# A change to a kernel

A Trainium2 kernel in raw Bass. Each change is traced through the code before it is run; then its result is given, and at the end why.

## The inputs

From the reference program:

~~~python
kernel_name = 'mk_seq_postln_d2_jaxref_r8_e5ca85'
~~~

The reference program's inputs, by name, type and shape:

~~~text
L0_attn_x: float32 [4, 512, 256]
L0_ffn_w_up_q: int32 [1024, 256]
L0_ffn_w_up_scale: float32 [1024, 4]
L0_ffn_b_up: float32 [1024]
L0_ffn_w_up_lora_a: float32 [256, 16]
L0_ffn_w_up_lora_b: float32 [16, 1024]
L0_ffn_w_down_q: int32 [256, 1024]
L0_ffn_w_down_scale: float32 [256, 16]
L0_ffn_b_down: float32 [256]
L0_ffn_w_down_lora_a: float32 [1024, 16]
L0_ffn_w_down_lora_b: float32 [16, 256]
L1_attn_W_key: float32 [64, 256]
L1_attn_W_value: float32 [64, 256]
L1_attn_W_output: float32 [256, 64]
L1_attn_W_shift: float32 [256, 256]
L1_attn_gate: float32 [256]
L1_attn_time_decay: float32 [64]
L1_attn_time_first: float32 [64]
L1_attn_ln_gamma: float32 [256]
L1_attn_ln_beta: float32 [256]
L1_ffn_gate_w: float32 [256, 8]
L1_ffn_w1: float32 [8, 256, 128]
L1_ffn_b1: float32 [8, 128]
L1_ffn_w2: float32 [8, 128, 256]
L1_ffn_b2: float32 [8, 256]
L1_ffn_shared_w1: float32 [256, 256]
L1_ffn_shared_b1: float32 [256]
L1_ffn_shared_w2: float32 [256, 256]
L1_ffn_shared_b2: float32 [256]
~~~

## The kernel

This version passes the check below. Parts that the changes do not touch are left out, as marked.

~~~python
from contextlib import ExitStack
import concourse.bass as bass
from concourse import mybir
F32 = mybir.dt.float32
F32R = mybir.dt.float32r
I32 = mybir.dt.int32
ALU = mybir.AluOpType
ACT = mybir.ActivationFunctionType
AX = mybir.AxisListType
P = 128
EPS = 1e-5
BLOCK = 64
RING = 3
FILLER = -3.0e38
TAKEN = 3.0e38
LN_SUMS, LN_STATS, LN_AGGR, LN_DONE = 2, 6, 10, 14
def post_ln_kernel(nc, x, up_q, up_scale, b_up, up_a, up_b, dn_q, dn_scale, b_down, dn_a, dn_b,
                   w_key, w_value, w_output, w_shift, gate, time_decay, time_first, ln_gamma,
                   ln_beta, gate_w, w1, b1, w2, b2, sw1, sb1, sw2, sb2, out):
    B, T, D = x.shape
    H = up_q.shape[0]
    R = up_a.shape[1]
    S = w_key.shape[0]
    E = gate_w.shape[1]
    DT, TT, HT = D // P, T // P, H // P
    SHT = sw1.shape[1] // P
    NU = E + SHT
    assert (D, T, S, E, w1.shape[2], B) == (256, 512, 64, 8, P, 4)
    with ExitStack() as ctx:
        def sb(name, shape, dt=F32):
            return ctx.enter_context(nc.sbuf_tensor(name, shape, dt))
        def pair(name, shape):
            return sb(name + "_hi", shape, F32R), sb(name + "_lo", shape, F32R)
        def sem(name):
            return ctx.enter_context(nc.semaphore(name))
        def f32(ap):
            return ap.bitcast(F32)
        bank = {n: ctx.enter_context(nc.psum_tensor(n, [P, 512], F32))
# ... lines 39 to 43 left out
        def tok(banks, t):
            return banks[t // 2][:, (t % 2) * D:(t % 2 + 1) * D]
# ... lines 46 to 51 left out
        gw_hl = pair("gate_w", [P, DT, E])
        w1_hl = pair("w1_w", [P, E, DT, P])
        w2_hl = pair("w2_w", [P, E, D])
        sw1_hl = pair("sw1_w", [P, DT, SHT * P])
        sw2_hl = pair("sw2_w", [P, SHT, D])
        b2_hl = pair("b2_rows", [P, D])
# ... lines 58 to 63 left out
        stage_q = sb("stage_q", [P, HT * D + DT * H])
        stage_lora = sb("stage_lora", [P, 3 * H])
        stage_sw = sb("stage_sw", [P, 2 * T])
        def view(buf, at, *shape):
            n = shape[0] * (shape[1] if len(shape) > 1 else 1) * (shape[2] if len(shape) > 2 else 1)
            ap = buf[:, at:at + n]
            if len(shape) == 2:
                return ap.rearrange("p (a b) -> p a b", a=shape[0])
            if len(shape) == 3:
                return ap.rearrange("p (a b c) -> p a b c", a=shape[0], b=shape[1])
            return ap
        w1r = view(stage_moe, 0, E, DT, P)
        w2r = view(stage_moe, E * D, E, D)
        GB = 4
# ... lines 78 to 96 left out
        sw1r = view(stage_sw, 0, DT, SHT * P)
        sw2r = view(stage_sw, T, SHT, D)
# ... lines 99 to 110 left out
        gwr = sb("gwr", [P, DT, E])
        b2r = sb("b2r", [P, D])
# ... lines 113 to 119 left out
        xin = sb("xin", [P, TT, D])
        x_hl = pair("x_or_x2T", [P, TT * D])
        x2T_hl = [p[:].rearrange("p (t n) -> p t n", t=DT) for p in x_hl]
        x_hl = [p[:].rearrange("p (t n) -> p t n", t=TT) for p in x_hl]
# ... lines 124 to 151 left out
        ld_x = sem("ld_x")
# ... lines 153 to 161 left out
        fold_v = sem("fold_v")
# ... lines 163 to 172 left out
        l1_hi = sem("l1_hi")
        l1_lo = sem("l1_lo")
        wsplit = sem("wsplit")
        t_ps = {n: sem(f"ps_{n}") for n in ("xT", "x1T", "x2T", "zT", "x3T")}
        t_hi = {n: sem(f"hi_{n}") for n in t_ps}
        t_lo = {n: sem(f"lo_{n}") for n in t_ps}
        ln = {n: sem(f"ln{n}") for n in range(1, 6)}
        ln_eps = {n: sem(f"ln_eps{n}") for n in range(1, 6)}
        ln_r = {n: sem(f"ln_rstd{n}") for n in range(1, 6)}
        x_parts = sem("x_parts")
        energy_ps = sem("energy_ps")
        soft_v = sem("soft_v")
        soft_e = sem("soft_e")
        PT_ps = sem("PT_ps")
        PT_hi = sem("PT_hi")
        PT_lo = sem("PT_lo")
        attn_ps = sem("attn_ps")
        res1 = sem("res1")
        hid_ps = sem("hid_ps")
# ... lines 192 to 196 left out
        shift_ps = sem("shift_ps")
# ... lines 198 to 207 left out
        g_bc = sem("g_bc")
        mhid_ps = sem("mhid_ps")
        mhid_r = sem("mhid_r")
        mhid_g = sem("mhid_g")
        mhid_hi = sem("mhid_hi")
        mhid_lo = sem("mhid_lo")
        moe_ps = sem("moe_ps")
        LN_OF = {1: (attn_ps, Mb), 2: (ffn_ps, Db), 3: (shift_ps, Mb), 4: (out_ps, Mb),
                 5: (moe_ps, Db)}
        N_GATE, N_SOFT, N_KV = 21, 5, 3
        L0 = [("x_split",), ("xT",), ("energy",), ("softmax",), ("PT",), ("attn",),
              ("ln_stats", 1), ("ln_apply", 1), ("x1T",)]
        L1 = [("x2T",), ("shift",), ("ln_stats", 3), ("ln_apply", 3), ("zT",), ("kv",), ("wkv",),
              ("outp",), ("ln_stats", 4), ("ln_apply", 4), ("x3T",), ("logits",), ("gating",),
              ("gT",)]
        def units(b, up, down, n, before=(), after=()):
            res = [(up, b, k) for k in range(LAG)] + list(before)
            for k in range(n):
                res += ([(up, b, k + LAG)] if k + LAG < n else []) + [(down, b, k)]
            return res
        LAG = 2
        def dense(m, f):
            res = []
            if m is not None:
                res = units(m, "eup", "edown", NU, before=[("gbias", m)])
            if f is not None:
                rest = units(f, "up", "down", HT)
                if m is not None:
                    res[-2:] = [rest[0], res[-2], rest[1], res[-1]]
                    rest = rest[LAG:]
            if m is not None:
                res += [("ln_stats", m, 5), ("ln_apply", m, 5)]
            if f is not None:
                res += rest + [("ln_stats", f, 2), ("ln_apply", f, 2)]
            return res
        def of(b, steps):
            return [(s[0], b, *s[1:]) for s in steps]
        def woven(main, side, at):
            res = []
            for i, s in enumerate(main):
                res.append(s)
                res += [side[n] for n, a in enumerate(at) if a == i]
            return res
        PLAN = {
            "start": [("x_split", 0), ("xT", 0), ("energy", 0), ("fold_up", 0), ("softmax", 0), ("PT", 0),
                      ("attn", 0), ("ln_stats", 0, 1), ("fold_down", 0), ("ln_apply", 0, 1), ("x1T", 0),
                      ("fold_l1", 0)],
            "first": [0, 1, 3, 4, 5, 7, 9, 11, 16],
            "second": [0, 1, 2, 3, 4, 5, 6, 7, 9, 10, 11, 12, 14, 17],
            "L0": [0, 1, 2, 4, 6, 8, 10, 11, 13],
            "L1": [14, 15, 17, 18, 20, 24, 25, 27, 30, 31, 33, 34, 36, 38],
            "last": [0, 1, 3, 4, 6, 7, 8, 10, 12, 13, 15, 16, 18, 20],
            "moe": 12,
        }
        PROLOGUE = PLAN["start"] + woven(dense(None, 0), of(1, L0), PLAN["first"])
        PROLOGUE.insert(len(PLAN["start"]) + PLAN["moe"], ("fold_moe", 0))
        PROLOGUE += woven(dense(None, 1), of(0, L1), PLAN["second"])
        def middle(i):
            return woven(dense(i - 1, i + 1), of(i + 1, L0) + of(i, L1), PLAN["L0"] + PLAN["L1"])
        LAST = woven(dense(B - 2, None), of(B - 1, L1), PLAN["last"]) + dense(B - 1, None)
        def slot(b):
            return 1 if isinstance(b, int) and b == B - 1 else 0
        def run(eng, ops):
            for s in PROLOGUE:
                if s[0] in ops:
                    ops[s[0]](*s[1:])
            for i in range(1, B - 1):
                for s in middle(i):
                    if s[0] in ops:
                        ops[s[0]](*s[1:])
            for s in LAST:
                if s[0] in ops:
                    ops[s[0]](*s[1:])
        block = ctx.enter_context(nc.Block())
        @block.sync
        def _(sp):
            def load_x(b):
                sp.dma_start(xin[:], x[b].rearrange("(t p) d -> p t d", p=P)).then_inc(ld_x, 16)
            load_x(0)
            sp.dma_start(upq, up_q.rearrange("(k p) d -> p k d", p=P)).then_inc(ld_up, 16)
            sp.dma_start(ups[:], up_scale.rearrange("(k p) c -> p k c", p=P)).then_inc(ld_up, 16)
            sp.wait_ge(zeroed, 1)
            sp.dma_start(upa[:, :, 0:R], up_a.rearrange("(t p) r -> p t r", p=P)).then_inc(ld_up, 16)
            sp.dma_start(upb[0:R, :], up_b).then_inc(ld_up, 16)
            sp.dma_start(bup_c[:], b_up.rearrange("(k p) -> p k", p=P),
                         allow_slow_non_contiguous=True).then_inc(ld_up, 16)
            sp.dma_start(dnq, dn_q.rearrange("(t p) h -> p t h", p=P)).then_inc(ld_dn, 16)
            sp.dma_start(dns[:], dn_scale.rearrange("(t p) c -> p t c", p=P)).then_inc(ld_dn, 16)
            sp.dma_start(dna[:, :, 0:R], dn_a.rearrange("(k p) r -> p k r", p=P)).then_inc(ld_dn, 16)
            sp.dma_start(dnb[0:R, :], dn_b).then_inc(ld_dn, 16)
            sp.dma_start(w1r, w1.rearrange("e (t p) h -> p e t h", p=P)).then_inc(ld_moe, 16)
            sp.dma_start(w2r, w2.rearrange("e p d -> p e d")).then_inc(ld_moe, 16)
            sp.dma_start(sw1r, sw1.rearrange("(t p) h -> p t h", p=P)).then_inc(ld_moe, 16)
            sp.dma_start(sw2r, sw2.rearrange("(t p) d -> p t d", p=P)).then_inc(ld_moe, 16)
            sp.dma_start(b2r[1:1 + E, :], b2).then_inc(ld_moe, 16)
            sp.dma_start(b2r[1 + E:1 + 2 * E, :], b2).then_inc(ld_moe, 16)
            sp.dma_start(b2r[1 + 2 * E:2 + 2 * E, :], sb2.rearrange("(a d) -> a d", a=1)).then_inc(ld_moe, 16)
            sp.dma_start(b1_c[:, 0:E], b1.rearrange("e p -> p e"),
                         allow_slow_non_contiguous=True).then_inc(ld_moe, 16)
            sp.dma_start(b1_c[:, E:NU], sb1.rearrange("(k p) -> p k", p=P),
                         allow_slow_non_contiguous=True).then_inc(ld_moe, 16)
            sp.dma_start(gwr[:], gate_w.rearrange("(t p) e -> p t e", p=P)).then_inc(ld_moe, 16)
            sp.wait_ge(ln[1], LN_SUMS)
            load_x(1)
            def save(b):
                sp.wait_ge(ln[5], b * LN_DONE + LN_DONE)
                sp.dma_start(out[b].rearrange("(t p) d -> p t d", p=P), obuf[:]).then_inc(saved, 16)
            for i in range(1, B - 1):
                sp.wait_ge(ln[1], i * LN_DONE + LN_SUMS)
                sp.dma_start(xin[:], x.rearrange("b (t p) d -> b p t d", p=P)[bass.ds(i + 1, 1)].rearrange("a p t d -> (a p) t d")).then_inc(ld_x, 16)
                sp.wait_ge(ln[5], (i - 1) * LN_DONE + LN_DONE)
                sp.dma_start(out.rearrange("b (t p) d -> b p t d", p=P)[bass.ds(i - 1, 1)].rearrange("a p t d -> (a p) t d"), obuf[:]).then_inc(saved, 16)
            for b in (B - 2, B - 1):
                save(b)
            sp.wait_ge(saved, 16 * (B + 1))
        @block.gpsimd
        def _(pool):
            g = nc.gpsimd
            g.memset(ident[:], 0.0).then_inc(id_ready, 1)
            pool.wait_ge(id_ready, 1)
            g.affine_select(out=ident[:], in_=ident[:], compare_op=ALU.not_equal, fill=1.0, base=0,
                            pattern=[[-1, P]], channel_multiplier=1).then_inc(id_ready, 1)
            for zero in (upa, upb, dna, dnb, b2r[:]):
                op = g.memset(zero, 0.0)
            op.then_inc(zeroed, 1)
            g.memset(mhalf[:], -0.5).then_inc(const_ready, 1)
            g.memset(logit[:], FILLER).then_inc(const_ready, 1)
            def x_split(b):
                pool.wait_ge(ld_x, b * 16 + 16)
                if not (isinstance(b, int) and b < 2):
                    pool.wait_ge(shift_ps, (b - 2) * 2 + 2)
                g.tensor_copy(x_hl[0][:], xin[:]).then_inc(x_parts, 1)
                pool.wait_ge(x_parts, b * 2 + 1)
                g.tensor_tensor(x_hl[1][:], xin[:], f32(x_hl[0][:]), ALU.subtract).then_inc(x_parts, 1)
            def ln_stats(b, n):
                if n == 1:
                    pool.wait_ge(const_ready, 3)
                pool.wait_ge(ln[n], b * LN_DONE + LN_AGGR)
                g.tensor_scalar(veps[:], mv[n][:, :, 1], EPS, None, ALU.add).then_inc(ln_eps[n], 1)
                pool.wait_ge(ln_eps[n], b + 1)
                g.tensor_tensor(rstd[n][:], veps[:], mhalf[:], ALU.pow).then_inc(ln_r[n], 1)
            def bias_row(b):
                pool.wait_ge(ld_bc, 16 * 5)
                if isinstance(b, int) and b == 0:
                    pool.wait_ge(dn_lo, 4)
                else:
                    pool.wait_ge(ln[2], (b - 1) * LN_DONE + LN_SUMS)
                pool.wait_ge(ln[1], b * LN_DONE + LN_DONE)
                for t in range(TT):
                    op = g.tensor_tensor(x1res[:, t, :], x1[:, t, :], bdown_bc[:], ALU.add)
                    op.then_inc(res1, 1)
            def keep_row(b):
                pool.wait_ge(fold_a, 3)
                pool.wait_ge(fold_v, 8)
                pool.wait_ge(ln[2], b * LN_DONE + LN_DONE)
                for t in range(TT):
                    g.tensor_tensor(x2keep[:, t, :], x2[:, t, :], keep_bc[:], ALU.mult).then_inc(keep2, 1)
            def fold_moe(_):
                pool.wait_ge(ld_moe, 16 * 10)
                parts = [(gw_hl, gwr), (b2_hl, b2r), (w1_hl, w1r), (w2_hl, w2r), (sw1_hl, sw1r),
                         (sw2_hl, sw2r)]
                for n, (hl, raw) in enumerate(parts):
                    g.tensor_copy(hl[0][:], raw[:]).then_inc(wsplit, 1)
                    pool.wait_ge(wsplit, 2 * n + 1)
                    g.tensor_tensor(hl[1][:], raw[:], f32(hl[0][:]), ALU.subtract).then_inc(wsplit, 1)
            def fold_l1(_):
                pool.wait_ge(l1_ps, 2)
                g.memset(gA[:], 0.0).then_inc(const_ready, 1)
                pool.wait_ge(const_ready, 4)
                g.memset(gA[:, :, 1 + 2 * E:2 + 2 * E], 1.0).then_inc(const_ready, 1)
                g.memset(gB[:], 0.0).then_inc(const_ready, 1)
            def gT(b):
                pool.wait_ge(gT_sb, b * 3 + 1)
                for e in range(GB):
                    g.drain()
                    g.partition_broadcast(gbc[:, e, :], gAT[32 * e:32 * e + 1, :],
                                          channels=P).then_inc(g_bc, 1)
                g.drain()
            def eup(b, k):
                if k + GB < E:
                    pool.wait_ge(gT_sb, b * 3 + 2)
                    pool.wait_ge(mhid_g, b * E + k + 1)
                    g.drain()
                    g.partition_broadcast(gbc[:, k, :], gBT[32 * k:32 * k + 1, :],
                                          channels=P).then_inc(g_bc, 1)
                    g.drain()
            def ln_apply(b, n):
                if n == 1:
                    bias_row(b)
                if n == 2:
                    keep_row(b)
            run(pool, {"x_split": x_split, "ln_stats": ln_stats, "ln_apply": ln_apply, "gT": gT,
                       "eup": eup, "fold_moe": fold_moe, "fold_l1": fold_l1})
        @block.scalar
        def _(act):
            a = nc.scalar
            for dst, src in ((bdown_bc, b_down), (gate_bc, gate), (gamma_bc, ln_gamma),
                             (beta_bc, ln_beta)):
                act.dma_start(dst[:], src.rearrange("(a d) -> a d", a=1).to_broadcast((P, D))).then_inc(ld_bc, 16)
            act.dma_start(gate_c[:, 0:DT], gate.rearrange("(t p) -> p t", p=P),
                          allow_slow_non_contiguous=True).then_inc(ld_bc, 16)
            act.dma_start(shr[:], w_shift.rearrange("(t p) d -> p t d", p=P)).then_inc(ld_l1, 16)
            act.dma_start(kvr[0:S, :], w_value).then_inc(ld_l1, 16)
            act.dma_start(kvr[S:2 * S, :], w_key).then_inc(ld_l1, 16)
            act.dma_start(wor[:, :, 0:S], w_output.rearrange("(t p) s -> p t s", p=P)).then_inc(ld_l1, 16)
            act.dma_start(wor[:, :, S:2 * S], w_output.rearrange("(t p) s -> p t s", p=P)).then_inc(ld_l1, 16)
            act.dma_start(tdec[0:S, 0:1], time_decay.rearrange("(s a) -> s a", a=1)).then_inc(ld_l1, 16)
            act.dma_start(tdec[S:2 * S, 0:1], time_first.rearrange("(s a) -> s a", a=1)).then_inc(ld_l1, 16)
            def turned(name, hl, b):
                for t in range(DT):
                    act.wait_ge(t_ps[name], b * DT + t + 1)
                    a.activation(hl[0][:, t, :], Tb[t][:], ACT.Copy).then_inc(t_hi[name], 1)
            def softmax(b):
                act.wait_ge(soft_v, b * N_SOFT + 2)
                for i in range(DT):
                    a.activation(prob[:, i, :], Mb[0][:, i * D:(i + 1) * D], ACT.Exp, bias=nmx[:, i:i + 1],
                                 accum_out=esum[:, i:i + 1]).then_inc(soft_e, 1)
            def PT(b):
                act.wait_ge(PT_ps, b + 1)
                a.activation(PT_hl[0][:].rearrange("p t d -> p (t d)"), Mb[1][:], ACT.Copy).then_inc(PT_hi, 1)
            def fold_up(_):
                act.wait_ge(lora_t, 1)
                a.activation(upaT[:], Db[1][:, 0:D], ACT.Copy).then_inc(lora_sb, 1)
                for i in range(2):
                    act.wait_ge(lora_t, 2 + i)
                    a.activation(dnaT[:, i * 512:(i + 1) * 512], Ub[i][:], ACT.Copy).then_inc(lora_sb, 1)
                for n in range(4):
                    act.wait_ge(up_ps, n + 1)
                    a.activation(up_hl[0][:, n // 2, (n % 2) * 512:(n % 2 + 1) * 512], (Db + Ub)[n][:],
                                 ACT.Copy).then_inc(up_hi, 1)
            def fold_down(_):
                for n in range(4):
                    act.wait_ge(dn_ps, n + 1)
                    a.activation(dn_hl[0][:, 2 * n:2 * n + 2, :].rearrange("p k d -> p (k d)"),
                                 (Db + Ub)[n][:], ACT.Copy).then_inc(dn_hi, 1)
                act.wait_ge(ld_bc, 16 * 5)
                a.activation(gate_bc[:], gate_bc[:], ACT.Tanh, scale=0.5).then_inc(fold_a, 1)
                a.activation(gate_c[:, DT:2 * DT], gate_c[:, 0:DT], ACT.Tanh, scale=0.5).then_inc(fold_a, 1)
                act.wait_ge(ld_l1, 16 * 7)
                a.activation(tdec[:, 1:2], tdec[:, 0:1], ACT.Exp).then_inc(fold_a, 1)
            def fold_l1(_):
                act.wait_ge(l1_ps, 1)
                a.activation(sh_hl[0][:].rearrange("p t d -> p (t d)"), Mb[0][:], ACT.Copy).then_inc(l1_hi, 1)
                act.wait_ge(l1_ps, 2)
                a.activation(kv_hl[0][:].rearrange("p t d -> p (t d)"), Mb[1][:, 0:D], ACT.Copy).then_inc(l1_hi, 1)
                a.activation(wo_hl[0][:], Mb[1][:, D:2 * D], ACT.Copy).then_inc(l1_hi, 1)
            def up(b, k):
                act.wait_ge(hid_ps, b * HT + k + 1)
                a.activation(rbuf[(NU + k) % RING], Ub[k % 2][:], ACT.Relu, bias=bup_c[:, k:k + 1]).then_inc(hid_r, 1)
                act.wait_ge(hid_r, b * HT + k + 1)
                a.activation(r_hi[(NU + k) % RING][:], rbuf[(NU + k) % RING], ACT.Copy).then_inc(hid_hi, 1)
            def kv(b):
                act.wait_ge(kv_ps, b + 1)
                a.activation(tanh_k[S:2 * S, :], Mb[0][S:2 * S, :], ACT.Tanh, bias=kvc[S:2 * S, 1:2],
                             scale=0.5).then_inc(kv_act, 1)
                act.wait_ge(kv_act, b * 2 + 1)
                a.activation(ex_k[0:S, :], tanh_k[S:2 * S, :], ACT.Exp, bias=kvc[S:2 * S, 2:3],
                             scale=kvc[S:2 * S, 2:3]).then_inc(kv_act, 1)
            def states_hi(b):
                act.wait_ge(kv_v, b * N_KV + 2)
                a.activation(st_hl[0:S, :], states[0:S, :], ACT.Copy).then_inc(st_hi, 1)
            def gating(b):
                act.wait_ge(gate_v, b * N_GATE + 11)
                a.activation(gexp[:], gexp[:], ACT.Exp).then_inc(gate_e, 1)
            def gT(b):
                act.wait_ge(gT_ps, b * 2 + 1)
                a.activation(gAT, Tb[0][:], ACT.Copy).then_inc(gT_sb, 1)
                act.wait_ge(gT_ps, b * 2 + 2)
                a.activation(gBT, Tb[1][:], ACT.Copy).then_inc(gT_sb, 1)
                a.activation(gAT_r[:], Tb[0][:], ACT.Copy).then_inc(gT_sb, 1)
            def eup(b, k):
                r = k % RING
                act.wait_ge(mhid_ps, b * NU + k + 1)
                a.activation(rbuf[r], Ub[k % 2][:], ACT.Gelu, bias=b1_c[:, k:k + 1]).then_inc(mhid_r, 1)
                if k < E:
                    act.wait_ge(mhid_g, b * E + k + 1)
                else:
                    act.wait_ge(mhid_r, b * NU + k + 1)
                a.activation(r_hi[r][:], rbuf[r], ACT.Copy).then_inc(mhid_hi, 1)
            run(act, {
                "xT": lambda b: turned("xT", xT_hl, b), "x1T": lambda b: turned("x1T", x1T_hl, b),
                "x2T": lambda b: turned("x2T", x2T_hl, b), "zT": lambda b: turned("zT", zT_hl, b),
                "x3T": lambda b: turned("x3T", x3T_hl[slot(b)], b), "softmax": softmax, "PT": PT,
                "fold_up": fold_up, "fold_down": fold_down, "fold_l1": fold_l1, "up": up, "kv": kv,
                "wkv": states_hi, "gating": gating, "gT": gT, "eup": eup})
        @block.vector
        def _(dve):
            v = nc.vector
            v.memset(pad[:], 0.0).then_inc(saved, 16)
            v.memset(decay[:], 1.0).then_inc(const_ready, 1)
            def turned(name, hl, b):
                for t in range(DT):
                    dve.wait_ge(t_hi[name], b * DT + t + 1)
                    v.tensor_tensor(hl[1][:, t, :], Tb[t][:], f32(hl[0][:, t, :]), ALU.subtract).then_inc(t_lo[name], 1)
            def ln_stats(b, n):
                ready, banks = LN_OF[n]
                y = {1: x1, 2: x2, 3: z, 4: x3[slot(b)], 5: obuf}[n]
                res = {1: xin, 2: x1res, 3: x2keep, 4: x2, 5: x3[slot(b)]}[n]
                base = b * LN_DONE
                if n == 2:
                    dve.wait_ge(res1, b * TT + TT)
                if n == 3:
                    dve.wait_ge(keep2, b * TT + TT)
                if n == 5:
                    dve.wait_ge(saved, b * 16 + 16)
                for i in range(2):
                    dve.wait_ge(ready, b * 2 + i + 1)
                    v.tensor_tensor(y[:, 2 * i:2 * i + 2, :].rearrange("p t d -> p (t d)"), banks[i][:],
                                    res[:, 2 * i:2 * i + 2, :].rearrange("p t d -> p (t d)"),
                                    ALU.add).then_inc(ln[n], 1)
                for t in range(TT):
                    dve.wait_ge(ln[n], base + t // 2 + 1)
                    v.bn_stats(stats[:, t, :], y[:, t, :]).then_inc(ln[n], 1)
                for t in range(TT):
                    dve.wait_ge(ln[n], base + LN_SUMS + TT)
                    v.bn_aggr(mv[n][:, t, :], stats[:, t, :]).then_inc(ln[n], 1)
            def ln_apply(b, n):
                dst = {1: x1, 2: x2, 3: z, 4: x3[slot(b)], 5: obuf}[n]
                dve.wait_ge(ln_r[n], b + 1)
                for t in range(TT):
                    v.tensor_scalar(dst[:, t, :], dst[:, t, :], mv[n][:, t, 0:1], rstd[n][:, t:t + 1],
                                    ALU.subtract, ALU.mult).then_inc(ln[n], 1)
            def softmax(b):
                base = b * N_SOFT
                dve.wait_ge(energy_ps, b + 1)
                v.tensor_reduce(mx[:], Mb[0][:].rearrange("p (i j) -> p i j", i=DT), AX.X, ALU.max).then_inc(soft_v, 1)
                dve.wait_ge(soft_v, base + 1)
                v.tensor_scalar(nmx[:], mx[:], -1.0, None, ALU.mult).then_inc(soft_v, 1)
                dve.wait_ge(soft_e, b * DT + DT)
                v.reciprocal(erec[:], esum[:]).then_inc(soft_v, 1)
                dve.wait_ge(soft_v, base + 3)
                for i in range(DT):
                    v.tensor_scalar(prob[:, i, :], prob[:, i, :], erec[:, i:i + 1], None, ALU.mult).then_inc(soft_v, 1)
            def PT(b):
                dve.wait_ge(PT_hi, b + 1)
                v.tensor_tensor(PT_hl[1][:].rearrange("p t d -> p (t d)"), Mb[1][:],
                                f32(PT_hl[0][:]).rearrange("p t d -> p (t d)"), ALU.subtract).then_inc(PT_lo, 1)
            def dequant(dst, q, scale, n):
                v.scalar_tensor_tensor(
                    out=dst.rearrange("p k (c j) -> p (k c) j", j=BLOCK),
                    in0=q.rearrange("p k (c j) -> p (k c) j", j=BLOCK), scalar=-7.5,
                    in1=scale[:].rearrange("p k (c a) -> p (k c) a", a=1).to_broadcast((P, n, BLOCK)),
                    op0=ALU.add, op1=ALU.mult).then_inc(fold_v, 1)
            def fold_up(_):
                dve.wait_ge(ld_up, 16 * 5)
                dequant(wq, upq, ups, HT * D // BLOCK)
                for n in range(4):
                    dst = (slice(None), n // 2, slice((n % 2) * 512, (n % 2 + 1) * 512))
                    dve.wait_ge(up_hi, n + 1)
                    v.tensor_tensor(up_hl[1][dst], (Db + Ub)[n][:], f32(up_hl[0][dst]), ALU.subtract).then_inc(up_lo, 1)
            def fold_down(_):
                dve.wait_ge(ld_dn, 16 * 4)
                dequant(wqd, dnq, dns, DT * H // BLOCK)
                for n in range(4):
                    dve.wait_ge(dn_hi, n + 1)
                    v.tensor_tensor(dn_hl[1][:, 2 * n:2 * n + 2, :].rearrange("p k d -> p (k d)"), (Db + Ub)[n][:],
                                    f32(dn_hl[0][:, 2 * n:2 * n + 2, :]).rearrange("p k d -> p (k d)"),
                                    ALU.subtract).then_inc(dn_lo, 1)
                dve.wait_ge(fold_a, 2)
                v.tensor_scalar(gate_c[:, 0:DT], gate_c[:, DT:2 * DT], 0.5, 0.5, ALU.mult, ALU.add).then_inc(fold_v, 1)
                v.tensor_scalar(keep_bc[:], gate_bc[:], -0.5, 0.5, ALU.mult, ALU.add).then_inc(fold_v, 1)
                dve.wait_ge(ld_l1, 16 * 7)
                dve.wait_ge(fold_v, 4)
                for t in range(DT):
                    v.tensor_scalar(shr[:, t, :], shr[:, t, :], gate_c[:, t:t + 1], None, ALU.mult).then_inc(fold_v, 1)
                v.tensor_tensor(kvb, kvr[:], beta_bc[:], ALU.mult).then_inc(fold_v, 1)
                v.tensor_tensor(kvr[:], kvr[:], gamma_bc[:], ALU.mult).then_inc(fold_v, 1)
                dve.wait_ge(fold_v, 8)
                v.tensor_reduce(kvc[:, 0:1], kvb, AX.X, ALU.add).then_inc(fold_v, 1)
                dve.wait_ge(fold_v, 9)
                v.tensor_scalar(kvc[:, 1:2], kvc[:, 0:1], 0.5, None, ALU.mult).then_inc(fold_v, 1)
                dve.wait_ge(fold_a, 3)
                v.tensor_scalar(kvc[:, 2:3], tdec[:, 1:2], -0.5, None, ALU.mult).then_inc(fold_v, 1)
                dve.wait_ge(const_ready, 3)
                v.tensor_scalar(decay[0:S, :], decay[0:S, :], tdec[0:S, 1:2], None, ALU.mult).then_inc(fold_v, 1)
            def fold_l1(_):
                dve.wait_ge(l1_hi, 1)
                v.tensor_tensor(sh_hl[1][:].rearrange("p t d -> p (t d)"), Mb[0][:],
                                f32(sh_hl[0][:]).rearrange("p t d -> p (t d)"), ALU.subtract).then_inc(l1_lo, 1)
                dve.wait_ge(l1_hi, 3)
                v.tensor_tensor(kv_hl[1][:].rearrange("p t d -> p (t d)"), Mb[1][:, 0:D],
                                f32(kv_hl[0][:]).rearrange("p t d -> p (t d)"), ALU.subtract).then_inc(l1_lo, 1)
                v.tensor_tensor(wo_hl[1][:], Mb[1][:, D:2 * D], f32(wo_hl[0][:]), ALU.subtract).then_inc(l1_lo, 1)
            def up(b, k):
                dve.wait_ge(hid_hi, b * HT + k + 1)
                r = (NU + k) % RING
                v.tensor_tensor(r_lo[r][:], rbuf[r], f32(r_hi[r][:]), ALU.subtract).then_inc(hid_lo, 1)
            def recur(b):
                dve.wait_ge(kv_act, b * 2 + 2)
                if isinstance(b, int) and b == 0 or True:
                    dve.wait_ge(fold_v, 12)
                v.scalar_tensor_tensor(out=wkv[0:S, :], in0=Mb[0][0:S, :], scalar=kvc[0:S, 0:1],
                                       in1=ex_k[0:S, :], op0=ALU.add, op1=ALU.mult).then_inc(kv_v, 1)
                dve.wait_ge(kv_v, b * N_KV + 1)
                v.tensor_tensor_scan(states[0:S, :], decay[0:S, :], wkv[0:S, :], 0.0, ALU.mult, ALU.add).then_inc(kv_v, 1)
                dve.wait_ge(st_hi, b + 1)
                v.tensor_tensor(st_hl[S:2 * S, :], states[0:S, :], f32(st_hl[0:S, :]), ALU.subtract).then_inc(kv_v, 1)
            def gating(b):
                base, n = b * N_GATE, [0]
                def step(op):
                    op.then_inc(gate_v, 1)
                    n[0] += 1
                def settle():
                    dve.wait_ge(gate_v, base + n[0])
# ... lines 612 to 643 left out
            def eup(b, k):
                r = k % RING
                if k < E:
                    dve.wait_ge(mhid_r, b * NU + k + 1)
                    dve.wait_ge(g_bc, b * E + k + 1)
                    v.tensor_tensor(rbuf[r], rbuf[r], gbc[:, k % GB, :], ALU.mult).then_inc(mhid_g, 1)
                dve.wait_ge(mhid_hi, b * NU + k + 1)
                v.tensor_tensor(r_lo[r][:], rbuf[r], f32(r_hi[r][:]), ALU.subtract).then_inc(mhid_lo, 1)
            run(dve, {
                "xT": lambda b: turned("xT", xT_hl, b), "x1T": lambda b: turned("x1T", x1T_hl, b),
                "x2T": lambda b: turned("x2T", x2T_hl, b), "zT": lambda b: turned("zT", zT_hl, b),
                "x3T": lambda b: turned("x3T", x3T_hl[slot(b)], b), "softmax": softmax, "PT": PT,
                "ln_stats": ln_stats, "ln_apply": ln_apply, "fold_up": fold_up, "fold_down": fold_down,
                "fold_l1": fold_l1, "up": up, "wkv": recur, "gating": gating, "eup": eup})
        @block.tensor
        def _(pe):
            mm = nc.tensor.matmul
            def three(dst, w_hl, m_hl, cols, rows, first, last):
                for i, (w, m) in enumerate(((0, 0), (0, 1), (1, 0))):
                    op = mm(dst, w_hl[w][cols], m_hl[m][rows], start=first and i == 0,
                            stop=last and i == 2, skip_group_check=True)
                return op
            def turn(src, name, after, b, count):
                for t in range(DT):
                    for c in range(TT):
                        if t == 0:
                            pe.wait_ge(after, b * count + count - TT + c + 1)
                        op = nc.tensor.transpose(Tb[t][:, c * P:(c + 1) * P], src[:, c, t * P:(t + 1) * P], ident[:])
                    op.then_inc(t_ps[name], 1)
            def xT(b):
                pe.wait_ge(id_ready, 2)
                pe.wait_ge(ld_x, b * 16 + 16)
                if not (isinstance(b, int) and b < 2):
                    pe.wait_ge(gT_sb, (b - 2) * 3 + 3)
                for t in range(DT):
                    for c in range(TT):
                        op = nc.tensor.transpose(Tb[t][:, c * P:(c + 1) * P], xin[:, c, t * P:(t + 1) * P], ident[:])
                    op.then_inc(t_ps["xT"], 1)
            def energy(b):
                pe.wait_ge(x_parts, b * 2 + 2)
                for i in range(DT):
                    for c in range(TT):
                        op = three(Mb[0][:, i * D:(i + 1) * D], x_hl, x_hl, (slice(None), c, slice(i * P, (i + 1) * P)),
                                   (slice(None), c, slice(None)), c == 0, c == TT - 1)
                op.then_inc(energy_ps, 1)
            def PT(b):
                pe.wait_ge(soft_v, b * N_SOFT + 5)
                for j in range(DT):
                    for i in range(DT):
                        op = nc.tensor.transpose(Mb[1][:, j * D + i * P:j * D + (i + 1) * P],
                                                 prob[:, i, j * P:(j + 1) * P], ident[:])
                op.then_inc(PT_ps, 1)
            def attn(b):
                pe.wait_ge(PT_lo, b + 1)
                pe.wait_ge(t_lo["xT"], b * DT + DT)
                for c in range(TT):
                    for j in range(DT):
                        op = three(tok(Mb, c), xT_hl, PT_hl, (slice(None), j, slice(c * P, (c + 1) * P)),
                                   (slice(None), j, slice(None)), j == 0, j == DT - 1)
                    if c % 2:
                        op.then_inc(attn_ps, 1)
            def fold_up(_):
                pe.wait_ge(ld_up, 16 * 5)
                for t in range(DT):
# ... lines 708 to 714 left out
                pe.wait_ge(lora_sb, 3)
                pe.wait_ge(fold_v, 1)
                for n in range(4):
                    t, half = n // 2, n % 2
# ... lines 719 to 724 left out
                    op.then_inc(up_ps, 1)
            def fold_down(_):
                pe.wait_ge(fold_v, 2)
                for n in range(4):
                    pe.wait_ge(up_lo, n + 1)
# ... lines 730 to 738 left out
                    op.then_inc(dn_ps, 1)
            def fold_l1(_):
                pe.wait_ge(ln[1], LN_SUMS)
                pe.wait_ge(fold_v, 8)
                for t in range(DT):
                    for e in range(DT):
                        op = nc.tensor.transpose(Mb[0][:, t * D + e * P:t * D + (e + 1) * P],
                                                 shr[:, e, t * P:(t + 1) * P], ident[:])
                op.then_inc(l1_ps, 1)
                for t in range(DT):
                    nc.tensor.transpose(Mb[1][:, t * P:(t + 1) * P], kvr[:, t * P:(t + 1) * P], ident[:])
                for t in range(DT):
                    op = nc.tensor.transpose(Mb[1][:, D + t * P:D + (t + 1) * P], wor[:, t, :], ident[:])
                op.then_inc(l1_ps, 1)
            def x1T(b):
                turn(x1, "x1T", ln[1], b, LN_DONE)
            def up(b, k):
                if k == 0:
                    pe.wait_ge(dn_lo, 4)
                    pe.wait_ge(t_lo["x1T"], b * DT + DT)
                if k >= 2:
                    pe.wait_ge(hid_r, b * HT + k - 1)
                elif not (isinstance(b, int) and b < 2):
                    pe.wait_ge(mhid_r, (b - 2) * NU + NU - 1 + k)
                for t in range(DT):
                    op = three(Ub[k % 2][:], up_hl, x1T_hl, (slice(None), t, slice(k * P, (k + 1) * P)),
                               (slice(None), t, slice(None)), t == 0, t == DT - 1)
                op.then_inc(hid_ps, 1)
            def down_of(k, r, hl, first, last):
                for c in range(TT):
                    op = three(tok(Db, c), (r_hi[r], r_lo[r]), hl, (slice(None), slice(c * P, (c + 1) * P)),
                               (slice(None), k if hl is not sw2_hl else k - E, slice(None)), first and c % 2 == 0, last)
                    if last and c % 2:
                        op.then_inc(moe_ps if hl is not dn_hl else ffn_ps, 1)
            def down(b, k):
                pe.wait_ge(hid_lo, b * HT + k + 1)
                if k == 0 and not (isinstance(b, int) and b < 2):
                    pe.wait_ge(ln[5], (b - 2) * LN_DONE + LN_SUMS)
                down_of(k, (NU + k) % RING, dn_hl, k == 0, k == HT - 1)
            def x2T(b):
                if not (isinstance(b, int) and b == B - 1):
                    pe.wait_ge(t_lo["x1T"], (b + 1) * DT + DT)
                else:
                    pe.wait_ge(gT_sb, (b - 1) * 3 + 3)
                turn(x2, "x2T", ln[2], b, LN_DONE)
            def shift(b):
                pe.wait_ge(l1_lo, 3)
                pe.wait_ge(t_lo["x2T"], b * DT + DT)
                for c in range(TT):
                    s = (c + TT // 2) % TT
                    for t in range(DT):
                        op = three(tok(Mb, c), x2T_hl, sh_hl, (slice(None), t, slice(s * P, (s + 1) * P)),
                                   (slice(None), t, slice(None)), t == 0, t == DT - 1)
                    if c % 2:
                        op.then_inc(shift_ps, 1)
            def zT(b):
                turn(z, "zT", ln[3], b, LN_DONE)
            def kv(b):
                pe.wait_ge(t_lo["zT"], b * DT + DT)
                for t in range(DT):
                    op = three(Mb[0][:], kv_hl, zT_hl, (slice(None), t, slice(None)), (slice(None), t, slice(None)),
                               t == 0, t == DT - 1)
                op.then_inc(kv_ps, 1)
            def outp(b):
                pe.wait_ge(kv_v, b * N_KV + 3)
                for c in range(TT):
                    for n in range(2):
                        op = mm(tok(Mb, c), st_hl[:, c * P:(c + 1) * P], wo_hl[n][:], start=n == 0, stop=n == 1,
                                skip_group_check=True)
                    if c % 2:
                        op.then_inc(out_ps, 1)
            def x3T(b):
                turn(x3[slot(b)], "x3T", ln[4], b, LN_DONE)
            def logits(b):
                pe.wait_ge(wsplit, 12)
                pe.wait_ge(t_lo["x3T"], b * DT + DT)
                for c in range(TT):
                    for t in range(DT):
                        op = three(Mb[1][:, c * E:(c + 1) * E], x3T_hl[slot(b)], gw_hl,
                                   (slice(None), t, slice(c * P, (c + 1) * P)), (slice(None), t, slice(None)),
                                   t == 0, t == DT - 1)
                op.then_inc(logit_ps, 1)
            def gT(b):
                pe.wait_ge(gate_v, b * N_GATE + N_GATE)
                for n, src in enumerate((gA, gB)):
                    for c in range(TT):
                        op = nc.tensor.transpose(Tb[n][:, c * P:(c + 1) * P], src[:, c, :], ident[:])
                    op.then_inc(gT_ps, 1)
            def eup(b, k):
                if k == 0:
                    pe.wait_ge(wsplit, 12)
                if k >= 2:
                    pe.wait_ge(mhid_r, b * NU + k - 1)
                elif not (isinstance(b, int) and b == B - 1):
                    pe.wait_ge(hid_r, (b + 1) * HT + HT - 1 + k)
                w, cols = (w1_hl, (slice(None), k)) if k < E else (sw1_hl, (slice(None),))
                for t in range(DT):
                    at = (*cols, t, slice(None)) if k < E else (slice(None), t, slice((k - E) * P, (k - E + 1) * P))
                    op = three(Ub[k % 2][:], w, x3T_hl[slot(b)], at, (slice(None), t, slice(None)), t == 0, t == DT - 1)
                op.then_inc(mhid_ps, 1)
            def gbias(b):
                pe.wait_ge(gT_sb, b * 3 + 3)
                pe.wait_ge(ln[2], (b + 1) * LN_DONE + LN_SUMS) if not (isinstance(b, int) and b == B - 1) else \
                    pe.wait_ge(ln[5], (b - 1) * LN_DONE + LN_SUMS)
                for c in range(TT):
                    for n in range(2):
                        mm(tok(Db, c), gAT_r[:, c * P:(c + 1) * P], b2_hl[n][:], start=n == 0 and c % 2 == 0, stop=False,
                           skip_group_check=True)
            def edown(b, k):
                pe.wait_ge(mhid_lo, b * NU + k + 1)
                down_of(k, k % RING, w2_hl if k < E else sw2_hl, False, k == NU - 1)
# ... lines 850 to 853 left out
_INS = ["L0_attn_x", "L0_ffn_w_up_q", "L0_ffn_w_up_scale", "L0_ffn_b_up", "L0_ffn_w_up_lora_a",
# ... lines 855 to 860 left out
def kernel(**inputs):
# ... lines 862 to 866 left out
    for name in _INS:
        a = np.ascontiguousarray(inputs[name])
        arrays[f"in_{name}"] = a
        args.append(nc.dram_tensor(f"in_{name}", a.shape, mybir.dt.from_np(a.dtype), kind="ExternalInput").ap())
    shape = inputs["L0_attn_x"].shape
    args.append(nc.dram_tensor("out_x", shape, F32, kind="ExternalOutput").ap())
# ... lines 873 to 876 left out
~~~

## The check

Each version is built for the chip and then run in the instruction-level simulator with its race detector on. The run must end, and the outputs must be finite and agree with the reference within bounds. A version can fail by a data race, a semaphore race, a deadlock, NaN or inf, wrong values, a read of memory that it has not written, or a refusal by the build. The simulator fills memory that was never written with NaN and refuses most reads of bytes that still belong to an earlier tile.

## Change 1, to the kernel above

~~~diff
--- before.py
+++ after.py
@@ -13,6 +13,16 @@
 RING = 3
 FILLER = -3.0e38
 TAKEN = 3.0e38
+PLAN = {
+    "start": [("x_split", 0), ("xT", 0), ("energy", 0), ("fold_up", 0), ("softmax", 0), ("PT", 0),
+              ("attn", 0), ("ln_stats", 0, 1), ("fold_down", 0), ("ln_apply", 0, 1), ("x1T", 0),
+              ("fold_l1", 0)],
+    "first": [0, 1, 3, 4, 5, 7, 9, 11, 16] + [2, 4, 8, 10, 12, 15],
+    "second": [0, 1, 2, 3, 4, 5, 6, 7, 9, 10, 11, 12, 14, 17],
+    "L0": [0, 1, 2, 4, 6, 8, 10, 11, 13],
+    "L1": [14, 15, 17, 18, 20, 24, 25, 27, 30, 31, 33, 34, 36, 38],
+    "last": [0, 1, 3, 4, 6, 7, 8, 10, 12, 13, 15, 16, 18, 20],
+}
 LN_SUMS, LN_STATS, LN_AGGR, LN_DONE = 2, 6, 10, 14
 def post_ln_kernel(nc, x, up_q, up_scale, b_up, up_a, up_b, dn_q, dn_scale, b_down, dn_a, dn_b,
                    w_key, w_value, w_output, w_shift, gate, time_decay, time_first, ln_gamma,
@@ -179,6 +189,7 @@
         ln = {n: sem(f"ln{n}") for n in range(1, 6)}
         ln_eps = {n: sem(f"ln_eps{n}") for n in range(1, 6)}
         ln_r = {n: sem(f"ln_rstd{n}") for n in range(1, 6)}
+        x_hi = sem("x_hi")
         x_parts = sem("x_parts")
         energy_ps = sem("energy_ps")
         soft_v = sem("soft_v")
@@ -214,7 +225,9 @@
         moe_ps = sem("moe_ps")
         LN_OF = {1: (attn_ps, Mb), 2: (ffn_ps, Db), 3: (shift_ps, Mb), 4: (out_ps, Mb),
                  5: (moe_ps, Db)}
+        N_SPLIT = 2 * (4 + E)
         N_GATE, N_SOFT, N_KV = 21, 5, 3
+        FOLD_MOE = [("fold_moe", n, 6) for n in range(6)]
         L0 = [("x_split",), ("xT",), ("energy",), ("softmax",), ("PT",), ("attn",),
               ("ln_stats", 1), ("ln_apply", 1), ("x1T",)]
         L1 = [("x2T",), ("shift",), ("ln_stats", 3), ("ln_apply", 3), ("zT",), ("kv",), ("wkv",),
@@ -248,20 +261,8 @@
                 res.append(s)
                 res += [side[n] for n, a in enumerate(at) if a == i]
             return res
-        PLAN = {
-            "start": [("x_split", 0), ("xT", 0), ("energy", 0), ("fold_up", 0), ("softmax", 0), ("PT", 0),
-                      ("attn", 0), ("ln_stats", 0, 1), ("fold_down", 0), ("ln_apply", 0, 1), ("x1T", 0),
-                      ("fold_l1", 0)],
-            "first": [0, 1, 3, 4, 5, 7, 9, 11, 16],
-            "second": [0, 1, 2, 3, 4, 5, 6, 7, 9, 10, 11, 12, 14, 17],
-            "L0": [0, 1, 2, 4, 6, 8, 10, 11, 13],
-            "L1": [14, 15, 17, 18, 20, 24, 25, 27, 30, 31, 33, 34, 36, 38],
-            "last": [0, 1, 3, 4, 6, 7, 8, 10, 12, 13, 15, 16, 18, 20],
-            "moe": 12,
-        }
-        PROLOGUE = PLAN["start"] + woven(dense(None, 0), of(1, L0), PLAN["first"])
-        PROLOGUE.insert(len(PLAN["start"]) + PLAN["moe"], ("fold_moe", 0))
-        PROLOGUE += woven(dense(None, 1), of(0, L1), PLAN["second"])
+        PROLOGUE = (PLAN["start"] + woven(dense(None, 0), of(1, L0) + FOLD_MOE[:6], PLAN["first"])
+                    + woven(dense(None, 1), of(0, L1), PLAN["second"]))
         def middle(i):
             return woven(dense(i - 1, i + 1), of(i + 1, L0) + of(i, L1), PLAN["L0"] + PLAN["L1"])
         LAST = woven(dense(B - 2, None), of(B - 1, L1), PLAN["last"]) + dense(B - 1, None)
@@ -332,13 +333,6 @@
             op.then_inc(zeroed, 1)
             g.memset(mhalf[:], -0.5).then_inc(const_ready, 1)
             g.memset(logit[:], FILLER).then_inc(const_ready, 1)
-            def x_split(b):
-                pool.wait_ge(ld_x, b * 16 + 16)
-                if not (isinstance(b, int) and b < 2):
-                    pool.wait_ge(shift_ps, (b - 2) * 2 + 2)
-                g.tensor_copy(x_hl[0][:], xin[:]).then_inc(x_parts, 1)
-                pool.wait_ge(x_parts, b * 2 + 1)
-                g.tensor_tensor(x_hl[1][:], xin[:], f32(x_hl[0][:]), ALU.subtract).then_inc(x_parts, 1)
             def ln_stats(b, n):
                 if n == 1:
                     pool.wait_ge(const_ready, 3)
@@ -362,14 +356,23 @@
                 pool.wait_ge(ln[2], b * LN_DONE + LN_DONE)
                 for t in range(TT):
                     g.tensor_tensor(x2keep[:, t, :], x2[:, t, :], keep_bc[:], ALU.mult).then_inc(keep2, 1)
-            def fold_moe(_):
+            small = [(gw_hl, gwr, slice(None)), (b2_hl, b2r, slice(None)), (sw1_hl, sw1r, slice(None)),
+                     (sw2_hl, sw2r, slice(None))]
+            parts = small + [(hl, raw, slice(e, e + 2)) for e in range(0, E, 2) for hl, raw in
+                             ((w1_hl, w1r), (w2_hl, w2r))]
+            def fold_moe(piece, pieces):
                 pool.wait_ge(ld_moe, 16 * 10)
-                parts = [(gw_hl, gwr), (b2_hl, b2r), (w1_hl, w1r), (w2_hl, w2r), (sw1_hl, sw1r),
-                         (sw2_hl, sw2r)]
-                for n, (hl, raw) in enumerate(parts):
-                    g.tensor_copy(hl[0][:], raw[:]).then_inc(wsplit, 1)
+                for n in range(len(parts) * piece // pieces, len(parts) * (piece + 1) // pieces):
+                    hl, raw, e = parts[n]
+                    if raw is gwr or raw is b2r:
+                        raw = raw[:]
+                    if n < len(small):
+                        hi, lo = hl[0][:], hl[1][:]
+                    else:
+                        hi, lo, raw = hl[0][:, e], hl[1][:, e], raw[:, e]
+                    g.tensor_copy(hi, raw).then_inc(wsplit, 1)
                     pool.wait_ge(wsplit, 2 * n + 1)
-                    g.tensor_tensor(hl[1][:], raw[:], f32(hl[0][:]), ALU.subtract).then_inc(wsplit, 1)
+                    g.tensor_tensor(lo, raw, f32(hi), ALU.subtract).then_inc(wsplit, 1)
             def fold_l1(_):
                 pool.wait_ge(l1_ps, 2)
                 g.memset(gA[:], 0.0).then_inc(const_ready, 1)
@@ -396,7 +399,7 @@
                     bias_row(b)
                 if n == 2:
                     keep_row(b)
-            run(pool, {"x_split": x_split, "ln_stats": ln_stats, "ln_apply": ln_apply, "gT": gT,
+            run(pool, {"ln_stats": ln_stats, "ln_apply": ln_apply, "gT": gT,
                        "eup": eup, "fold_moe": fold_moe, "fold_l1": fold_l1})
         @block.scalar
         def _(act):
@@ -413,6 +416,13 @@
             act.dma_start(wor[:, :, S:2 * S], w_output.rearrange("(t p) s -> p t s", p=P)).then_inc(ld_l1, 16)
             act.dma_start(tdec[0:S, 0:1], time_decay.rearrange("(s a) -> s a", a=1)).then_inc(ld_l1, 16)
             act.dma_start(tdec[S:2 * S, 0:1], time_first.rearrange("(s a) -> s a", a=1)).then_inc(ld_l1, 16)
+            def x_split(b):
+                act.wait_ge(ld_x, b * 16 + 16)
+                if not (isinstance(b, int) and b < 2):
+                    act.wait_ge(shift_ps, (b - 2) * 2 + 2)
+                for i in range(2):
+                    half = slice(2 * i, 2 * i + 2)
+                    a.activation(x_hl[0][:, half, :], xin[:, half, :], ACT.Copy).then_inc(x_hi, 1)
             def turned(name, hl, b):
                 for t in range(DT):
                     act.wait_ge(t_ps[name], b * DT + t + 1)
@@ -485,6 +495,7 @@
                     act.wait_ge(mhid_r, b * NU + k + 1)
                 a.activation(r_hi[r][:], rbuf[r], ACT.Copy).then_inc(mhid_hi, 1)
             run(act, {
+                "x_split": x_split,
                 "xT": lambda b: turned("xT", xT_hl, b), "x1T": lambda b: turned("x1T", x1T_hl, b),
                 "x2T": lambda b: turned("x2T", x2T_hl, b), "zT": lambda b: turned("zT", zT_hl, b),
                 "x3T": lambda b: turned("x3T", x3T_hl[slot(b)], b), "softmax": softmax, "PT": PT,
@@ -495,6 +506,12 @@
             v = nc.vector
             v.memset(pad[:], 0.0).then_inc(saved, 16)
             v.memset(decay[:], 1.0).then_inc(const_ready, 1)
+            def x_split(b):
+                for i in range(2):
+                    half = slice(2 * i, 2 * i + 2)
+                    dve.wait_ge(x_hi, b * 2 + i + 1)
+                    v.tensor_tensor(x_hl[1][:, half, :], xin[:, half, :], f32(x_hl[0][:, half, :]),
+                                    ALU.subtract).then_inc(x_parts, 1)
             def turned(name, hl, b):
                 for t in range(DT):
                     dve.wait_ge(t_hi[name], b * DT + t + 1)
@@ -504,6 +521,8 @@
                 y = {1: x1, 2: x2, 3: z, 4: x3[slot(b)], 5: obuf}[n]
                 res = {1: xin, 2: x1res, 3: x2keep, 4: x2, 5: x3[slot(b)]}[n]
                 base = b * LN_DONE
+                if n == 1 and not (isinstance(b, int) and b == 0):
+                    dve.wait_ge(res1, (b - 1) * TT + TT)
                 if n == 2:
                     dve.wait_ge(res1, b * TT + TT)
                 if n == 3:
@@ -594,8 +613,7 @@
                 v.tensor_tensor(r_lo[r][:], rbuf[r], f32(r_hi[r][:]), ALU.subtract).then_inc(hid_lo, 1)
             def recur(b):
                 dve.wait_ge(kv_act, b * 2 + 2)
-                if isinstance(b, int) and b == 0 or True:
-                    dve.wait_ge(fold_v, 12)
+                dve.wait_ge(fold_v, 12)
                 v.scalar_tensor_tensor(out=wkv[0:S, :], in0=Mb[0][0:S, :], scalar=kvc[0:S, 0:1],
                                        in1=ex_k[0:S, :], op0=ALU.add, op1=ALU.mult).then_inc(kv_v, 1)
                 dve.wait_ge(kv_v, b * N_KV + 1)
@@ -650,6 +668,7 @@
                 dve.wait_ge(mhid_hi, b * NU + k + 1)
                 v.tensor_tensor(r_lo[r][:], rbuf[r], f32(r_hi[r][:]), ALU.subtract).then_inc(mhid_lo, 1)
             run(dve, {
+                "x_split": x_split,
                 "xT": lambda b: turned("xT", xT_hl, b), "x1T": lambda b: turned("x1T", x1T_hl, b),
                 "x2T": lambda b: turned("x2T", x2T_hl, b), "zT": lambda b: turned("zT", zT_hl, b),
                 "x3T": lambda b: turned("x3T", x3T_hl[slot(b)], b), "softmax": softmax, "PT": PT,
@@ -680,9 +699,10 @@
                         op = nc.tensor.transpose(Tb[t][:, c * P:(c + 1) * P], xin[:, c, t * P:(t + 1) * P], ident[:])
                     op.then_inc(t_ps["xT"], 1)
             def energy(b):
-                pe.wait_ge(x_parts, b * 2 + 2)
                 for i in range(DT):
                     for c in range(TT):
+                        if i == 0 and c % 2 == 0:
+                            pe.wait_ge(x_parts, b * 2 + c // 2 + 1)
                         op = three(Mb[0][:, i * D:(i + 1) * D], x_hl, x_hl, (slice(None), c, slice(i * P, (i + 1) * P)),
                                    (slice(None), c, slice(None)), c == 0, c == TT - 1)
                 op.then_inc(energy_ps, 1)
@@ -810,7 +830,7 @@
             def x3T(b):
                 turn(x3[slot(b)], "x3T", ln[4], b, LN_DONE)
             def logits(b):
-                pe.wait_ge(wsplit, 12)
+                pe.wait_ge(wsplit, N_SPLIT)
                 pe.wait_ge(t_lo["x3T"], b * DT + DT)
                 for c in range(TT):
                     for t in range(DT):
@@ -826,7 +846,7 @@
                     op.then_inc(gT_ps, 1)
             def eup(b, k):
                 if k == 0:
-                    pe.wait_ge(wsplit, 12)
+                    pe.wait_ge(wsplit, N_SPLIT)
                 if k >= 2:
                     pe.wait_ge(mhid_r, b * NU + k - 1)
                 elif not (isinstance(b, int) and b == B - 1):
~~~

### Trace

1. The diff, hunk by hunk.
 - `PLAN` moves to module level, loses `"moe"`, and `"first"` gains 2, 4, 8, 10, 12, 15.
 - A new semaphore `x_hi`, plus `N_SPLIT` and `FOLD_MOE` (six pieces).
 - `PROLOGUE` is rebuilt without the insert.
 - Pool loses `x_split`. Its waits went with it: `ld_x`, `shift_ps`, and `x_parts` at 2b+1.
 - `fold_moe(piece, pieces)` works on 12 parts, touching gw, b2, sw1, sw2, w1, w2 and `wsplit`.
 - Scalar gains `x_split` (xin to `x_hl[0]`, `x_hi`). Vector gains `x_split` (`x_hl[1]`, `x_parts`).
 - Vector `ln_stats` with n = 1 gains a `res1` wait; `recur` loses a condition that was always true.
 - `energy` waits `x_parts` per half. `logits` and `eup` wait `wsplit` at `N_SPLIT`.

2. Weaving. `HT` is 8, since `dn_hl` is written in four pairs. `dense(None, 0)` is up0, up1, then (up2, down0) to (up7, down5), down6, down7: indices 0 to 15, with ln_stats at 16 and ln_apply at 17. The side list has 9 + 6 = 15 entries and `at` has 15. Entries 9 to 14 land after main steps 2, 4, 8, 10, 12, 15, so none is dropped. Only Pool has the op `fold_moe`, and `ops[s[0]](*s[1:])` passes (n, 6), which matches its two parameters.

3. Counts of `wsplit`. `small` is 4 parts and `range(0, 8, 2)` gives 4 slices times 2, so 12 parts and 24 increments. `N_SPLIT = 2 * (4 + E)` = 24. Piece 0 covers parts 0 and 1, piece 3 covers 6 and 7, piece 5 covers 10 and 11. For part 7 the wait is 15: fourteen earlier increments plus its own copy. All come from Pool. Slices (0,2) to (6,8) cover E = 8 for w1 and w2. `gwr` and `b2r` become `raw[:]`; `sw1r` and `sw2r` are already views. `logits(0)` comes in the second woven list, after every piece, so the value is reachable.

4. Operands. `hl[0][:, e]` is [P, 2, 2, 128] for w1 and [P, 2, 256] for w2, matching `raw[:, e]`. Scalar reads fp32 SBUF and writes float32r with Copy, a form already used in `turned`. Vector subtracts two SBUF tensors that both cover 128 partitions, so their start quadrants agree. Nothing here is illegal.

5. Data of `x_split`. Half 0 is tokens 0 and 1, half 1 is 2 and 3. Vector waits `x_hi >= 2b + i + 1`. `energy` waits 2b + 1 at c = 0 and 2b + 2 at c = 2, and reads only index c of `x_hl`. With i = 1 everything is already present. For b = 3 the values are 7 and 8, out of 8 in total. Each semaphore has one incrementing engine.

6. Does Vector write `x_hl[1]` while PE still reads it as x2T? Scalar waits `shift_ps` at (b-2)*2+2 and Vector waits on Scalar's increment, so for b = 2 both are behind `shift(0)`, which follows `energy(1)` on PE. For b = 1, `ld_x >= 32` follows `load_x(1)`, behind `ln[1] >= 2`, behind `attn_ps`, behind `energy(0)`. Closed by Scalar's `shift_ps` wait, and for b = 1 by `act.wait_ge(ld_x, b * 16 + 16)`.

7. Is `xin` overwritten too early? SP reloads after the ln1 sums of the same batch. Those wait `attn_ps`, which follows `energy` and therefore `x_parts` and `x_hi`. PE's transposes of `xin` precede `attn` on its queue. Ordered.

8. What did Pool's `x_split` order implicitly? `x_parts(b)` from Pool used to follow `bias_row(b-1)`, which reads `x1`, before Vector rewrote `x1` in `ln_stats(b, 1)`. That edge is gone, and `dve.wait_ge(res1, (b - 1) * TT + TT)` replaces it: 4 for b = 1, 12 for b = 3. For `x2`, `keep_row(b-1)` is covered because `ln_stats(b-1, 3)` waits `keep2` before `ln_stats(b, 2)` on Vector. `x1res` is guarded by `ln[2]`, and `veps` and `rstd` by `ln_r`.

9. PSUM bank `Mb[0]`: `energy(b)` overwrites it. `x_parts` now comes from Vector, behind all its earlier reads of `Mb` in plan order, including `fold_l1` for b = 1. Scalar's reads of that bank in `fold_l1` were waited for through `l1_hi` by Vector. For b = 2 the last readers are Vector's `ln_stats(0, 4)` and the `kv` consumers, all earlier on Vector or waited for there. This is stricter than before.

10. Could the new waits deadlock? First woven list: Scalar up(0,0), then `x_split(1)` needs `ld_x` 32, available after `ln[1] >= 2`. Vector up(0,0), then waits `x_hi` 3. `res1 >= 4` needs `bias_row(0)`, which needs `dn_lo` 4 and `ln[1] >= 14`, both earlier on Vector. Middle i = 1: `x_split(2)` sits after eup(0,0). Scalar's eup needs `mhid_g` from Vector's eup, which precedes Vector's `x_split`. `res1 >= 8` needs `bias_row(1)`, behind `ln[2] >= 2`, from the first list. Last trip, `x_split(3)` in middle 2: its load waits `ln[1] >= 30` and, on SP, `ln[5] >= 14`, reached at the end of middle 1. No cycle.

11. Staging reuse. `stage_moe` is read by Pool until the piece after step 15, `stage_sw` only in piece 1. Before the change, the whole fold preceded Pool's `ln_stats(1, 1)`, so Vector's `ln_apply(1, 1)` stood behind it through `ln_r[1]`. Now pieces 3, 4 and 5 come after that Pool step. Which buffer is first written in the gap? Vector's `ln_stats(0, 2)` writes `x2`, with waits `res1` 4 and `ffn_ps` that do not follow those pieces. Buffers such as `x1`, `prob`, `rbuf` and `x1T_hl` were written before the old fold too. `z`, `x3`, `gbc` and `gAT` come behind `keep2`, which Pool raises after all pieces. `x2` as a view of `stage_moe` could race. The declarations of `x2`, of `gbc` and of the remaining views are left out, so this stays unsettled. No printed line ties `x2` to a stage.

12. Pool against itself: `gbc` may reuse `stage_moe`. A core could run ahead only over its own partitions, but `partition_broadcast` crosses cores, and `g.drain()` stands before each one. It also follows `gT_sb`, which is behind `gating` and `logits`, and `logits` waits `wsplit` at 24. Closed.

13. Weighing. Counts, operands, lost edges and queue order all close. The riskiest new access is Vector writing `x1` beside Pool's `bias_row`, closed by the added `res1` wait. The residual doubt is an unseen alias of `x2` with the MoE staging, which would be a data race. A pass is expected.

Verdict before the run: it passes the check (chance of passing: 80 in 100).

### Result

The version passed the check.

## Why change 1 passed

A near version failed with a data race:

~~~text
RaceCondition: Single-core race (core 0)
WRITE(stage_q) without proper synchronization with prior op READ(stage_q) which is Pool instruction #17, but this WRITE is only synchronized with Pool instructions through #16.
Prior Instruction I-110 :  PL TensorTensor wait:S[ln1]>=14 out=[dt.float32@stage_q_set+2048:[[4096, 128], [1, 256]]] in=[dt.float32@stage_q_set+1024:[[4096, 128], [1, 256]], dt.float32@bdown_bc_set:[[256, 128], [1, 256]]] op=AluOpType.add  update:S[res1]++1
[cut]
~~~

From that version to this one:

~~~diff
--- before.py
+++ after.py
@@ -522,4 +522,6 @@
                 res = {1: xin, 2: x1res, 3: x2keep, 4: x2, 5: x3[slot(b)]}[n]
                 base = b * LN_DONE
+                if n == 1 and not (isinstance(b, int) and b == 0):
+                    dve.wait_ge(res1, (b - 1) * TT + TT)
                 if n == 2:
                     dve.wait_ge(res1, b * TT + TT)
@@ -612,6 +614,5 @@
             def recur(b):
                 dve.wait_ge(kv_act, b * 2 + 2)
-                if isinstance(b, int) and b == 0 or True:
-                    dve.wait_ge(fold_v, 12)
+                dve.wait_ge(fold_v, 12)
                 v.scalar_tensor_tensor(out=wkv[0:S, :], in0=Mb[0][0:S, :], scalar=kvc[0:S, 0:1],
                                        in1=ex_k[0:S, :], op0=ALU.add, op1=ALU.mult).then_inc(kv_v, 1)
~~~

The easiest place to break was Vector's rewrite of `x1` in `ln_stats(b, 1)` while Pool's `bias_row(b-1)` may still be reading `x1`. In the earlier kernel, Pool ran `x_split(b)` after `bias_row(b-1)`. The path from its `x_parts` through `energy`, `attn_ps` and Vector's sums carried that order. With `x_split` on Scalar and Vector, no Pool increment remains on the path.

The added line `dve.wait_ge(res1, (b - 1) * TT + TT)` restores it. It asks for 4, 8 and 12 at b = 1, 2, 3, and `bias_row` raises `res1` by 4 per batch. Only b = 1 needs it: for b = 2 and 3, Vector's `ln_stats(b-1, 2)` comes earlier in its queue and has already waited for the same value.

The near version lacked this wait. Its message names Pool instruction #17, an add that reads `stage_q_set+1024` and `bdown_bc_set` and updates `S[res1]++1`, so it is a `bias_row` add. It says the WRITE was synchronized with Pool only through #16. The writing instruction is cut; it is likely Vector's sum for `ln_stats(1, 1)`. The other differing line only drops a condition that was always true.

The deciding rule is that an overwrite must be ordered after every earlier read by another engine. It comes from the message; the Trainium skill's big-picture page agrees that engines run in parallel and synchronize only through semaphores.

On a chip. No chip run of this version is shown, and a pass in the simulator leaves that open.

The trace in hindsight. Step 8 decided it: it found the lost Pool edge and the `res1` wait that replaces it.

Step 4 is false in "a form already used in `turned`": `turned` reads `Tb`, which TensorE transposes write, so PSUM. The SBUF form stands in Scalar's `up`, which copies `rbuf` to `r_hi`.

Step 10 is false in "reached at the end of middle 1": `ln_apply` for (0, 5) is main index 24 of 0 to 40. Neither slip changes the outcome.

Step 11 rested on left-out declarations. The pass settles, for the simulator, its doubt about `x2` and the MoE staging. The message places the add's operands, likely `x1` and `x1res`, in `stage_q`.

To carry over. When work moves off an engine, list the buffers that engine read earlier in its queue and whose overwrite was ordered only through the moved work's semaphore. Check that each has a wait of its own, with its value recounted per batch.
